# A change to a kernel

A Trainium2 kernel in raw Bass. Each change is traced through the code before it is run; then its result is given, and at the end why.

## The inputs

From the reference program:

~~~python
kernel_name = 'mk_macaron_d4_jaxref_r8_46a4c3'
~~~

The reference program's inputs, by name, type and shape:

~~~text
L0_attn_x: float32 [2, 1024, 128]
L0_attn_log_A: float32 [128]
L0_attn_B_w: float32 [128, 128]
L0_attn_B_b: float32 [128]
L0_attn_C_w: float32 [128, 128]
L0_attn_C_b: float32 [128]
L0_ffn_cn_w1: float32 [128, 128]
L0_ffn_cn_b1: float32 [128]
L0_ffn_cn_w2: float32 [128, 64]
L0_ffn_cn_b2: float32 [64]
L0_ffn_cn_w3: float32 [64, 32]
L0_ffn_cn_b3: float32 [32]
L0_ffn_cn_w4: float32 [32, 1]
L0_ffn_cn_b4: float32 [1]
L0_ffn_gc_w1: float32 [128, 64]
L0_ffn_gc_b1: float32 [64]
L0_ffn_gc_w2: float32 [64, 32]
L0_ffn_gc_b2: float32 [32]
L0_ffn_gc_w3: float32 [32, 1]
L0_ffn_gc_b3: float32 [1]
L0_ffn_adaptive_range: float32 [1]
L1_attn_Wq: float32 [128, 128]
L1_attn_bq: float32 [128]
L1_attn_Wk: float32 [128, 128]
L1_attn_bk: float32 [128]
L1_attn_Wv: float32 [128, 128]
L1_attn_bv: float32 [128]
L1_attn_Wo: float32 [128, 128]
L1_attn_bo: float32 [128]
L1_ffn_router_w: float32 [128, 8]
L1_ffn_up_w: float32 [7, 128, 512]
L1_ffn_gate_w: float32 [7, 128, 512]
L1_ffn_down_w: float32 [7, 512, 128]
L1_ffn_shared_up_w: float32 [128, 512]
L1_ffn_shared_gate_w: float32 [128, 512]
L1_ffn_shared_down_w: float32 [512, 128]
L2_attn_norm_w: float32 [128]
L2_attn_norm_b: float32 [128]
L2_attn_qkv_w: float32 [384, 128]
L2_attn_qkv_b: float32 [384]
L2_attn_proj_w: float32 [128, 128]
L2_attn_proj_b: float32 [128]
L2_ffn_w1_w: float32 [512, 128]
L2_ffn_w1_s: float32 [512]
L2_ffn_w2_w: float32 [512, 128]
L2_ffn_w2_s: float32 [512]
L2_ffn_h1_w: float32 [512, 512]
L2_ffn_h1_s: float32 [512]
L2_ffn_h2_w: float32 [512, 512]
L2_ffn_h2_s: float32 [512]
L2_ffn_w3_w: float32 [128, 512]
L2_ffn_w3_s: float32 [128]
L3_attn_norm1_w: float32 [128]
L3_attn_norm2_w: float32 [128]
L3_attn_g_wq: float32 [128, 128]
L3_attn_g_kv_down: float32 [128, 32]
L3_attn_g_k_up: float32 [32, 32]
L3_attn_g_v_up: float32 [32, 32]
L3_attn_g_wo: float32 [128, 128]
L3_attn_l_wq: float32 [128, 128]
L3_attn_l_wk: float32 [128, 32]
L3_attn_l_wv: float32 [128, 32]
L3_attn_l_wo: float32 [128, 128]
L3_ffn_Wg: float32 [128, 32]
L3_ffn_W1: float32 [32, 128, 64]
L3_ffn_W2: float32 [32, 64, 128]
L3_ffn_W3: float32 [32, 128, 64]
L3_ffn_Ws1: float32 [128, 128]
L3_ffn_Ws2: float32 [128, 128]
L3_ffn_Ws3: float32 [128, 128]
~~~

## The kernel

This version passes the check below. Parts that the changes do not touch are left out, as marked.

~~~python
from contextlib import ExitStack
import numpy as np
import concourse.bass as bass
from concourse import mybir
ALU = mybir.AluOpType
ACT = mybir.ActivationFunctionType
AX = mybir.AxisListType
F32 = mybir.dt.float32
BF16 = mybir.dt.bfloat16
U16 = mybir.dt.uint16
I32 = mybir.dt.int32
P = 128
# ... lines 13 to 16 left out
CH = 512
NC = N // CH
TPC = CH // P
# ... lines 20 to 55 left out
class Core:
    def __init__(self, nc, ctx):
        self.nc, self.ctx = nc, ctx
# ... lines 59 to 66 left out
        self.zero = self.sb(ctx, "zero", [P, 8 * ROW])
# ... lines 68 to 71 left out
        self.psum = ctx.enter_context(nc.psum_tensor("psum", [P, 8, CH], F32))
    def sb(self, ctx, name, shape, dt=F32):
# ... lines 74 to 90 left out
    def constant_products(self, pe, bank, n, at=0, wide=2 * P):
        for _ in range(n):
            pe.matmul(self.psum[:, bank, at:at + wide], self.c("ident"), self.const[:, 0:wide], start=True, stop=True, skip_group_check=True)
# ... lines 94 to 96 left out
class LayerNorm:
    BANKS = (6, 7)
    def __init__(self, core, ctx, tag, banks=BANKS, ahead=0, call=None):
        self.k = core
        self.call = call
        self.banks = banks
# ... lines 103 to 109 left out
        self.xnT_ready = core.sem(ctx, tag + "xnT_ready")
        if call is not None:
            self.joined = core.sem(ctx, tag + "joined")
    def join(self, v, c):
        if self.call is None:
# ... lines 115 to 119 left out
    def statistics(self, v, c):
        k = self.k
        tiles = range(TPC * c, TPC * (c + 1))
        if self.call is not None:
# ... lines 124 to 136 left out
    def vector(self, v):
        self.statistics(v, self.ahead)
        for c in range(self.ahead, NC):
            if c + 1 < NC:
                self.statistics(v, c + 1)
            self.normalise(v, c)
# ... lines 143 to 150 left out
    def tensor(self, pe, c):
        k = self.k
        if c >= 2:
            pe.wait_ge(self.xnT_ready, c - 1)
        for t in range(TPC):
            if c >= self.ahead:
                pe.wait_ge(self.xn_ready, TPC * (c - self.ahead) + t + 1)
            ins = pe.transpose(k.psum[:, self.banks[c % len(self.banks)], t * P:(t + 1) * P], k.xn[:, TPC * c + t, :], k.c("ident"))
        ins.then_inc(self.turned, 1)
    def scalar(self, act, c):
        k = self.k
        act.wait_ge(self.turned, c + 1)
        act.activation(k.xnT[:, c * CH:(c + 1) * CH], k.psum[:, self.banks[c % len(self.banks)], :], ACT.Copy).then_inc(self.xnT_ready, 1)
class Ahead:
    def __init__(self, core, ctx, tag, src, dst, behind=None, rms_eps=None, grow=None, eps=LN_EPS):
# ... lines 166 to 213 left out
class FrontNorm:
    def __init__(self, core, ctx, tag, on_scalar=False, places=PLACES, banks=None, by_vector=()):
        self.k = core
        self.places = places
        self.banks = banks
        self.by_vector = by_vector
        self.minus = core.sb(ctx, tag + "minus", [P, NT]) if on_scalar else None
# ... lines 221 to 224 left out
        self.rstd_ready = core.sem(ctx, tag + "rstd_ready") if on_scalar else self.root_ready
        if on_scalar:
            self.minus_step = core.sem(ctx, tag + "minus_step")
        self.xn_ready = core.sem(ctx, tag + "xn_ready")
        if by_vector:
            self.xn_by_vector = core.sem(ctx, tag + "xn_by_vector")
        self.turned = core.sem(ctx, tag + "turned")
        self.xnT_ready = core.sem(ctx, tag + "xnT_ready")
    def tiles(self, p):
        return range(TPC * self.places[p], TPC * (self.places[p] + 1))
    def source(self, p, i):
        k = self.k
        if self.banks is None:
            return k.x[:, TPC * self.places[p] + i, :]
        return k.psum[:, self.banks[p], i * P:(i + 1) * P]
    def wait_rows(self, eng, p, n=TPC):
        if p in self.by_vector:
            eng.wait_ge(self.xn_by_vector, TPC * self.by_vector.index(p) + n)
# ... lines 243 to 251 left out
    def pool(self, g, p):
# ... lines 253 to 257 left out
        minus = self.minus is not None and p not in self.by_vector
# ... lines 259 to 266 left out
    def vector(self, v, p, from_x=False):
        k = self.k
        v.wait_ge(self.var_ready, TPC * (p + 1))
        v.wait_ge(self.root_ready, p + 1)
        done = self.xn_by_vector if p in self.by_vector else self.xn_ready
        for i, t in enumerate(self.tiles(p)):
            src = k.x[:, t, :] if from_x else self.source(p, i)
            v.tensor_scalar(k.xn[:, t, :], src, k.meanvar[:, t, 0:1], k.rstd[:, t:t + 1],
                            ALU.subtract, ALU.mult).then_inc(done, 1)
    def scalar(self, act, p):
        k = self.k
        act.wait_ge(self.rstd_ready, p + 1)
        for i, t in enumerate(self.tiles(p)):
            act.activation(k.xn[:, t, :], self.source(p, i), ACT.Identity, bias=self.minus[:, t:t + 1],
                           scale=k.rstd[:, t:t + 1]).then_inc(self.xn_ready, 1)
# ... lines 282 to 287 left out
    def copy(self, act, p, bank, total=None):
        k = self.k
        act.wait_ge(self.turned, p + 1)
        act.activation(k.xnT[:, p * CH:(p + 1) * CH], k.psum[:, bank, :], ACT.Copy, accum_out=total).then_inc(self.xnT_ready, 1)
# ... lines 292 to 304 left out
        a, _ = L0_COLS[name]
# ... lines 306 to 308 left out
def later_loads(core, sp, dram, loads, sorted_x, routed_y, cleared, shared_load):
# ... lines 310 to 314 left out
    for call in range(2):
        for rows in (sorted_x[call], routed_y[call][0:sorted_x[call].shape[0], :]):
            K, W = rows.shape[0] // (8 * P), 8 * rows.shape[1]
            zeros = core.zero[:, 0:W].unsqueeze(1).broadcast_to([P, K, W])
            sp.dma_start(rows.rearrange("(k p r) w -> p k (r w)", p=P, r=8), zeros).then_inc(cleared, 16)
def front_stage(core, w0, w0_in, w0_rest, first, later, tag):
# ... lines 321 to 323 left out
    L2_BANK, L3_BANK, CTX_BANK = 4, 6, 7
    TAIL_BANK = (4, 5, 7, 6)
# ... lines 326 to 328 left out
    HALF = P // 2
    def w(name, rows=P):
        a, n = L0_COLS[name]
        return w0[0:rows, a:a + n]
    with ExitStack() as ctx:
# ... lines 334 to 340 stand in the diff
        hid2 = core.sb(ctx, tag + "hid2", [P, NC // 2, CH])
        hid3 = core.sb(ctx, tag + "hid3", [64, NC // 2, CH])
        gate = core.sb(ctx, tag + "gate", [P, NC, CH])
        prod = core.sb(ctx, tag + "prod", [P, NC, CH])
        halves = core.sb(ctx, tag + "halves", [P, NC, CH])
# ... lines 346 to 388 left out
        def latest(eng, cyc, p):
            call, i = divmod(cyc, CYCLES)
            if i == 0:
                eng.wait_ge(norms[2 * call].xnT_ready, p + 1)
# ... lines 393 to 419 left out
        def _(v):
# ... lines 421 to 426 left out
                s.chain(v.tensor_reduce(behind[:, :], core.c("earlier"), AX.X, ALU.add))
# ... lines 428 to 438 left out
            def decay_row():
                v.wait_ge(decay_ready, 1)
                s.chain(v.tensor_scalar(decay[:, :], decay[:, :], 0.5, 0.5, ALU.mult, ALU.add))
                v.tensor_scalar(decays[:, :], core.zero[:, 0:CH], decay[:, 0:1], None, ALU.add).then_inc(decays_ready, 1)
# ... lines 443 to 508 left out
            v.memset(core.zero[:, :], 0.0).then_inc(core.zero_set, 1)
# ... lines 510 to 528 left out
            joined_statistics(2)
            joined_statistics(3)
            scan(0)
            scan(1)
            scanned_statistics(0)
# ... lines 534 to 539 stand in the diff
            norms[2].vector(v, 3)
            shifts(1)
            first_cycle(3)
            middle_cycle(4)
            last_cycle(5)
# ... lines 545 to 552 left out
        def _(pe):
# ... lines 554 to 559 left out
            def layer2(cyc, q):
                for p in (2 * q, 2 * q + 1):
                    pe.wait_ge(hid1_ready, cyc * NC + p + 1)
                    if cyc == CYCLES:
                        pe.wait_ge(kept, TAIL_BANK.index(L2_BANK + q) + 1)
# ... lines 565 to 567 left out
            def layer3(cyc, q):
                a, _ = L0_COLS["cn_w3"]
                pe.wait_ge(hid2_ready, cyc * PAIRS + q + 1)
                if cyc == CYCLES:
                    pe.wait_ge(kept, TAIL_BANK.index(L3_BANK + q) + 1)
                if L3_BANK + q == CTX_BANK:
# ... lines 574 to 582 left out
            def global_layer(call, i):
                name, rows, cols, src = (("gc_w1", 128, 64, ctx_sum), ("gc_w2", 64, 32, g1), ("gc_w3", 32, 128, g2))[i]
                dst = core.psum[0:cols, CTX_BANK, NB * i:NB * (i + 1)]
# ... lines 586 to 589 left out
                pe.wait_ge(norms[2 * call].xnT_ready, NC)
                if call:
                    pe.wait_ge(kept, TAIL_BANK.index(CTX_BANK) + 1)
# ... lines 593 to 619 left out
            def open_with_x(call, p):
                cyc = CYCLES * (call + 1) - 1
                bank = TAIL_BANK[p]
# ... lines 623 to 628 left out
                pe.matmul(core.psum[:, bank, :], core.c("ident"), x_of(p), start=True, stop=False, skip_group_check=True)
            def add_output(cyc, p):
                pe.wait_ge(out_ready, outs(cyc, p))
                for t in range(TPC):
# ... lines 633 to 638 stand in the diff
            def output_bias(p):
                row = w("C_b", 1).unsqueeze(1).broadcast_to([1, TPC, D])
                norms[1].wait_rows(pe, p)
                pe.matmul(core.psum[:, TAIL_BANK[p], :].rearrange("p (t d) -> p t d", d=D), core.c("ones")[0:1, :], row,
                          start=False, stop=False, skip_group_check=True)
            def output_product(p):
                pe.wait_ge(h_ready, p + 1)
                for t in range(TPC):
                    ins = pe.matmul(core.psum[:, TAIL_BANK[p], t * P:(t + 1) * P], h[:, p, t * P:(t + 1) * P], w("C_wT"),
# ... lines 648 to 660 stand in the diff
            head(0)
            cycle(1)
            layer4(1, 1)
            cycle(2)
# ... lines 665 to 670 left out
            open_with_x(0, 1)
            add_output(2, 1)
            open_with_x(0, 2)
            add_output(2, 2)
# ... lines 675 to 694 stand in the diff
            layer1(3, 0)
            layer1(3, 1)
            norms[2].turn(pe, 2, 2)
            norms[2].turn(pe, 3, 3)
# ... lines 699 to 711 left out
            core.constant_products(pe, SCAN_BANK[0], 4)
        @block.scalar
        def _(act):
            def global_net(call, layer):
                act.wait_ge(ctx_pe, 3 * call + layer + 1)
                if layer == 0:
                    ins = act.activation(g1[:, :], core.psum[0:64, CTX_BANK, 0:NB], ACT.Gelu, bias=w("gc_b1", 64), scale=SUMS)
                elif layer == 1:
                    ins = act.activation(g2[:, :], core.psum[0:32, CTX_BANK, NB:2 * NB], ACT.Gelu, bias=w("gc_b2", 32))
                else:
                    act.wait_ge(half_ready, 2)
                    ins = act.activation(gth[:, :], core.psum[:, CTX_BANK, 2 * NB:3 * NB], ACT.Tanh, bias=half_b[:, 1:2], scale=0.5)
# ... lines 724 to 737 left out
            def sums_of(p):
                return ctx_sum[:, p:p + 1]
            def keep(call, p):
                if call == 0:
                    norms[2].wait_rows(act, p)
                else:
                    act.wait_ge(back, NC + LAST.index(p) + 1)
                    if p in NEXT:
                        act.wait_ge(norms[3].var_ready, TPC * (NEXT.index(p) + 1))
                act.activation(x_of(p), core.psum[:, TAIL_BANK[p], :], ACT.Copy).then_inc(kept, 1)
# ... lines 748 to 778 left out
            norms[0].copy(act, 0, 0, sums_of(0))
            norms[0].copy(act, 1, 1, sums_of(1))
            act.wait_ge(w0_in, 16)
            gelu1(0, 0)
            norms[0].copy(act, 2, 2, sums_of(2))
            gelu1(0, 1)
            norms[0].copy(act, 3, 3, sums_of(3))
# ... lines 786 to 791 left out
            norms[1].copy(act, 0, SCAN_BANK[0])
            norms[1].scalar(act, 1)
            input_bias(0)
            norms[1].copy(act, 1, SCAN_BANK[1])
            norms[1].scalar(act, 2)
            input_bias(1)
            norms[1].copy(act, 2, SCAN_BANK[2])
            norms[1].scalar(act, 3)
            input_bias(2)
            norms[1].copy(act, 3, SCAN_BANK[3])
# ... lines 802 to 816 stand in the diff
            cycle(5)
            for p in range(NC):
                keep(1, p)
def top1_stage(core, ahead, w1, w1_in, dram_experts, shared, shared_in, sorted_x, routed_y, cleared, scattered, returned, call, tag, later=False, last_work=None):
    nc = core.nc
    E, HT = 8, 4
# ... lines 823 to 833 left out
    with ExitStack() as ctx:
        ln = LayerNorm(core, ctx, tag, ahead=ahead)
# ... lines 836 to 923 left out
        def _(act):
# ... lines 925 to 953 left out
            if last_work is not None:
                last_work(act)
        @block.tensor
        def _(pe):
            pe.wait_ge(w1_in, 16)
            def logits(c):
                pe.wait_ge(ln.xnT_ready, c + 1)
# ... lines 961 to 969 left out
            def shared_gate(n):
                c, j = divmod(n if n < SHARED else n - BLOCKS, HT)
                xc = core.xnT[:, c * CH:(c + 1) * CH]
                if n == 0:
                    pe.wait_ge(shared_in, 16)
                if n >= 2:
                    pe.wait_ge(silu_ready, n - 1)
                pe.matmul(core.psum[:, GATE[n % 2], :], shared[:, GATE_AT + j * P:GATE_AT + (j + 1) * P], xc, start=True, stop=True).then_inc(gate_pe, 1)
            def shared_upper(n):
                c, j = divmod(n if n < SHARED else n - BLOCKS, HT)
                xc = core.xnT[:, c * CH:(c + 1) * CH]
                if 2 <= n < EARLY + 2:
                    pe.wait_ge(upper_ready, n - 1)
                elif n >= EARLY + 2:
                    hid_done(pe, n - 2)
                pe.matmul(core.psum[:, UP[n % 2], :], shared[:, UP_AT + j * P:UP_AT + (j + 1) * P], xc, start=True, stop=True).then_inc(up_pe, 1)
            def shared_up(n):
                shared_gate(n)
                shared_upper(n)
# ... lines 989 to 1018 left out
            def down(k, e):
                pe.wait_ge(hidT_ready, k + 1)
                pe.wait_ge(out_read, FRONT + k - 1)
                for j in range(HT):
                    ins = pe.matmul(core.psum[:, DOWN[(FRONT + k) % 2], 0:D], block_hidT[:, k % 2, j * P:(j + 1) * P], weights(e, DOWN_AT + j * P, D),
                                    start=(j == 0), stop=(j == HT - 1))
# ... lines 1025 to 1040 stand in the diff
                shared_up(n)
            shared_down(1)
            shared_down(2)
            pe.wait_ge(table_ready, 1)
            pe.wait_ge(experts_in, 16 * (E - 1))
# ... lines 1046 to 1065 left out
            core.constant_products(pe, HIDT, 9 if later else 3)
# ... lines 1067 to 1176 left out
def mlp_stage(core, w2, w2_in, tag, ahead, norms, call=None):
    nc = core.nc
    HT = 4
# ... lines 1180 to 1193 left out
    with ExitStack() as ctx:
        ln = LayerNorm(core, ctx, tag, ahead=ahead, call=call)
# ... lines 1196 to 1256 left out
        def _(act):
# ... lines 1258 to 1268 left out
            def keep(u, p, which, read_by):
                for j in range(HALF):
                    act.wait_ge(product_pe, multiplied(u, p, j))
                    if u and read_by is not None:
                        act.wait_ge(summed, sum_of(u - 1, read_by, j))
                    dst = kept[:, which, j, :] if which < 2 else result(u, HALF + j, 1)
                    act.activation(dst, core.psum[:, BANK_A + j, :], ACT.Copy).then_inc(kept_ready, 1)
            def gelu(u, row, side, which=None):
                scale = ("sh1", "sh2")[u // 2]
                for j in range(HALF):
                    dst = result(u, HALF * row + j, side)
                    if which is None:
# ... lines 1281 to 1286 left out
            for u in range(UNITS):
                keep(u, P1, 0, C11)
                gelu(u, 0, 0, C11)
                keep(u, P6, 1, C21)
                keep(u, P5, 2, None)
# ... lines 1292 to 1295 left out
        def _(pe):
            pe.wait_ge(w2_in, 16)
            ln.tensor(pe, 0)
            for c in range(NC):
                pe.wait_ge(ln.xnT_ready, c + 1)
# ... lines 1301 to 1372 left out
            core.constant_products(pe, BANK_A, 11 if call is not None else 6)
        @block.vector
        def _(v):
# ... lines 1376 to 1379 left out
            if call is not None:
# ... lines 1381 to 1393 left out
            for c in range(NC):
                for j in range(HT):
                    n = c * HT + j
                    if call is not None and n == 1:
                        ln.statistics(v, 2)
                    if call is not None and n == 2:
# ... lines 1400 to 1468 left out
class Norm:
    BANKS = (6, 7)
    def __init__(self, core, ctx, tag, src, dst, rms=False, eps=LN_EPS, ahead=0, grow=None):
# ... lines 1472 to 1480 left out
        self.xnT_ready = core.sem(ctx, tag + "xnT_ready")
# ... lines 1482 to 1500 left out
    def vector(self, v):
        self.statistics(v, self.ahead)
        for c in range(self.ahead, NC):
            if c + 1 < NC:
                self.statistics(v, c + 1)
            self.normalise(v, c)
# ... lines 1507 to 1522 left out
    def tensor(self, pe, c):
        k = self.k
        if c >= 2:
            pe.wait_ge(self.xnT_ready, c - 1)
# ... lines 1527 to 1531 left out
    def scalar(self, act, c, gain=1.0, bias=0.0):
        k = self.k
        act.wait_ge(self.turned, c + 1)
        act.activation(k.xnT[:, c * CH:(c + 1) * CH], k.psum[:, self.BANKS[c % 2], :], ACT.Identity, bias=bias, scale=gain).then_inc(self.xnT_ready, 1)
class Stacks:
    PARTS = 3
    GUARDS = slice(96, 96 + PARTS)
    def __init__(self, core, ctx, tag, sems, scratch, rows, key_shape, ring, ahead, pair=1):
# ... lines 1540 to 1548 left out
    def blank(self, sp, zero, blanked):
        unused = slice(self.PARTS ** 2 * HD, P)
        k = self.ks[unused, :, :, :].rearrange("r s h t -> r (s h t)") if len(self.ks.shape) == 4 else self.ks[unused, :, :].rearrange("r s t -> r (s t)")
        for rows in (self.qs[unused, :, :, :, :].rearrange("r s f h t -> r (s f h t)"), k):
            dst = rows.bitcast(F32).rearrange("r (n c) -> r n c", c=CH)
            sp.dma_start(dst, zero[unused, 0:CH].unsqueeze(1).broadcast_to(dst.shape)).then_inc(blanked, 16)
# ... lines 1555 to 1567 left out
        step, odd = divmod(c, self.pair)
# ... lines 1569 to 1597 left out
    def scalar(self, act, p):
        for i, step in enumerate(self.steps):
            source = self.stacks.last[i]
            if p:
                act.wait_ge(self.rest_ready[i], p)
                source = self.rest[i]
            elif step >= 2:
                act.wait_ge(self.spilled[i][step % 2], 16 * (self.stacks.PARTS, self.stacks.pair)[i] * (step // 2))
            act.activation(self.parts[i][:, p, step % 2, :], source, ACT.Copy).then_inc(self.part_ready[i], 1)
    def vector(self, v, p):
        for i, step in enumerate(self.steps):
            v.wait_ge(self.part_ready[i], p)
            if p > 1:
                v.wait_ge(self.rest_ready[i], p - 1)
            v.tensor_tensor(self.rest[i], self.stacks.last[i] if p == 1 else self.rest[i], self.parts[i][:, p - 1, step % 2, :],
                            ALU.subtract).then_inc(self.rest_ready[i], 1)
# ... lines 1614 to 1618 left out
class Split:
# ... lines 1620 to 1652 left out
    def sync_all(self, sp):
        half = NC // NB
        self.stacks.blank(sp, self.k.zero, self.blanked)
# ... lines 1656 to 1662 left out
class BankSplit:
    PARTS = 3
    def __init__(self, core, ctx, tag, banks, stacks):
        self.k, self.banks, self.stacks = core, banks, stacks
# ... lines 1667 to 1675 left out
    def part(self, act, step, p, i):
# ... lines 1677 to 1682 left out
        act.activation(self.parts[i][:, p, step % 2, :], self.banks[i][step % 2], ACT.Copy).then_inc(self.part_ready[i], 1)
    def subtract(self, pe, step, p, i):
        n = self.banks[i][step % 2].shape[0]
        pe.wait_ge(self.part_ready[i], self.PARTS * step + p)
        pe.matmul(self.banks[i][step % 2], self.minus[0:n, 0:n], self.parts[i][:, p - 1, step % 2, :], start=False, stop=True,
# ... lines 1688 to 1690 left out
    def sync_all(self, sp):
        half = NC // NB
        self.stacks.blank(sp, self.k.zero, self.blanked)
# ... lines 1694 to 1714 left out
    def scalar(self, act):
        act.wait_ge(self.w3_in, 16)
        for f, name in enumerate(("cos", "sin")):
            for g in range(GROUP):
                dst = self.wide[:, f, :, g * GROUP * HD:(g + 1) * GROUP * HD].rearrange("p k (d h) -> p k d h", h=GROUP)
                src = self.w(name).rearrange("p (k d) -> p k d", d=HD).unsqueeze(3).broadcast_to([P, self.TILES, HD, GROUP])
                act.activation(dst, src, ACT.Copy).then_inc(self.wide_ready, 1)
def rope_project_stage(core, w3, w3_in, rope, v_all, stacks, tag):
# ... lines 1723 to 1730 left out
    with ExitStack() as ctx:
        ln = LayerNorm(core, ctx, tag, banks=(NORM_BANK, V_BANK, NORM_BANK, NORM_BANK))
# ... lines 1733 to 1757 left out
        def _(pe):
            def product(c, n):
                i, turned = ORDER[n]
                pe.wait_ge(ln.xnT_ready, c + 1)
# ... lines 1762 to 1766 left out
            def values(c):
                pe.wait_ge(ln.xnT_ready, 2 if c == 0 else c + 1)
# ... lines 1769 to 1773 left out
            for i in range(2):
                pe.matmul(totals[i], core.zero[0:1, 0:P], core.zero[0:1, 0:CH], start=True, stop=True).then_inc(seeded, 1)
# ... lines 1776 to 1790 left out
            pe.wait_ge(ln.xnT_ready, NC - 1)
# ... lines 1792 to 1803 left out
            core.constant_products(pe, NORM_BANK, 8)
# ... lines 1805 to 1884 left out
def attend_guarded_stage(core, late_load, masks, masks_in, v_all, stacks, ones, w_out, w_out_in, b_out, out, tag, norms):
# ... lines 1886 to 1893 left out
    LAG = 2
    SLOTS = 3
    MAX_BANK = (3, 4, 5)
    O_BANK = (6, 7)
# ... lines 1898 to 1947 left out
    with ExitStack() as ctx:
# ... lines 1949 to 2064 left out
        def _(pe):
            pe.wait_ge(masks_in, 16)
            pe.wait_ge(w_out_in, 16)
            pe.matmul(core.psum[:, O_BANK[1], 0:D], b_out[0], b_out[1], start=True, stop=True).then_inc(bias_pe, 1)
            def bank_of(i):
                if i >= len(MAX_BANK):
                    pe.wait_ge(max_read, i - len(MAX_BANK) + 1)
# ... lines 2072 to 2077 stand in the diff
                last = hi == (qt + 1) * P
                for k, hh in enumerate(range(h0, h0 + heads)):
                    end = k == heads - 1
                    ins = by_quarters(pe, bank[:, k * wide:(k + 1) * wide], qs[0:ROWS, n % RING, qt // KPH, hh, qt % KPH * P:(qt % KPH + 1) * P], ks[0:ROWS, n % RING, hh, lo:hi],
                                      start=k == 0, stop=end and not last)
# ... lines 2083 to 2097 left out
            def scores(n, u):
# ... lines 2099 to 2105 left out
                if count >= SLOTS:
                    pe.wait_ge(probs_ready, count - SLOTS + 1)
                bank = core.psum[:, count % SLOTS, :]
# ... lines 2109 to 2170 left out
            core.constant_products(pe, MAX_BANK[0], 3)
            for b in range(BLOCKS - LAG, BLOCKS):
                values(GROUPS - 1, b)
            core.constant_products(pe, MAX_BANK[0], 1)
            turn(GROUPS - 1, 1)
            core.constant_products(pe, MAX_BANK[0], 1)
            pe.wait_ge(o_ready, 2 * GROUPS)
            project_turn(NC - 1, O_BANK[1])
            core.constant_products(pe, MAX_BANK[0], 1)
            project(NC - 1, O_BANK[0])
        @block.scalar
        def _(act):
            def exps(n, u):
# ... lines 2184 to 2189 left out
                src = core.psum[:, count % SLOTS, 0:heads * wide].rearrange("p (h q) -> p h q", q=wide)
# ... lines 2191 to 2284 left out
def attend_causal_stage(core, masks, masks_in, v_all, stacks, w_out, w_out_in, out, tag, norms):
# ... lines 2286 to 2292 left out
    LAG = 2
    SLOTS = 3
    O_BANK = (6, 7)
# ... lines 2296 to 2312 left out
    with ExitStack() as ctx:
# ... lines 2314 to 2319 left out
        keep = core.sb(ctx, tag + "keep", [P, P])
# ... lines 2321 to 2371 left out
        def _(pe):
            pe.wait_ge(w_out_in, 16)
            def scores(n, u):
# ... lines 2375 to 2379 left out
                if count >= SLOTS:
                    pe.wait_ge(probs_ready, count - SLOTS + 1)
                for hh in range(h0, h0 + heads):
                    bank, off = place(hh, heads, wide, count % SLOTS)
                    end = hh == h0 + heads - 1 or place(hh + 1, heads, wide, count % SLOTS)[0] != bank
# ... lines 2385 to 2444 left out
            core.constant_products(pe, 0, 1)
            turn(GROUPS - 1, 1)
            core.constant_products(pe, 0, 1)
            pe.wait_ge(o_ready, 2 * GROUPS)
# ... lines 2449 to 2455 stand in the diff
                b, h0, heads = units[u]
                half, kt, at, wide, diagonal = blocks[b]
                count = n * UNITS + u
                if u == first_unit[b] and n * BLOCKS + b >= PROBS:
                    act.wait_ge(pv_pe, n * BLOCKS + b - PROBS + 1)
                act.wait_ge(score_pe, count + 1)
                at_bank = 2 * (count % SLOTS)
# ... lines 2463 to 2484 left out
        def _(v):
# ... lines 2486 to 2490 left out
            def mask_probs(n, b):
                v.wait_ge(probs_ready, n * UNITS + first_unit[b + 1])
                part = probs[:, (n * BLOCKS + b) % PROBS, :, 0:P]
                v.tensor_tensor(part, part, keep[:, :].unsqueeze(1).broadcast_to([P, G, P]), ALU.mult).then_inc(masked, 1)
# ... lines 2495 to 2505 left out
            v.tensor_scalar(keep[:, :], mask("past_query"), -1.0, None, ALU.is_ge).then_inc(keep_ready, 1)
# ... lines 2507 to 2541 left out
def attend_band_stage(core, masks, masks_in, v_all, stacks, window, w_out, w_out_in, out, also, tag):
# ... lines 2543 to 2550 left out
    REACH = SUB + window
# ... lines 2552 to 2556 left out
    LAG = 2
    SLOTS = 2
    TURN_BANK, Y_BANK, O_BANK = 4, 5, 6
    PROJECT = {GPB * UNITS + 1: 0, GPB * UNITS + 4: 1}
    with ExitStack() as ctx:
# ... lines 2562 to 2567 left out
        keep = core.sb(ctx, tag + "keep", [P, REACH])
# ... lines 2569 to 2613 left out
        def _(pe):
            def scores(step):
# ... lines 2616 to 2618 left out
                if step >= SLOTS:
                    pe.wait_ge(probs_ready, step - SLOTS + 1)
                for i in range(PER_UNIT):
                    for j in range(4):
# ... lines 2623 to 2625 left out
                        dst = core.psum[rows, step % SLOTS * PER_UNIT + i, 0:WIDE].rearrange("p (h q) -> p h q", q=REACH)
# ... lines 2627 to 2665 left out
            def project(c, bank):
                pe.wait_ge(oT_ready, c + 1)
                for t in range(TPC):
                    ins = pe.matmul(core.psum[:, bank, t * P:(t + 1) * P], core.xnT[:, c * CH + t * P:c * CH + (t + 1) * P], w_out, start=True, stop=True)
                ins.then_inc(y_pe, 1)
# ... lines 2671 to 2676 stand in the diff
                    values(step - LAG)
                if u == 0 and n:
                    turn(n - 1, 0)
                if u == 2 and n:
                    turn(n - 1, 1)
                if step in PROJECT:
                    c = PROJECT[step]
                    pe.wait_ge(o_ready, 2 * GPB - 1 + c)
                    project_turn(c, TURN_BANK)
# ... lines 2686 to 2696 left out
            project_turn(NC - 2, TURN_BANK)
# ... lines 2698 to 2704 left out
        def _(act):
# ... lines 2706 to 2714 left out
            for step in range(STEPS):
# ... lines 2716 to 2719 left out
                src = core.psum[:, step % SLOTS * PER_UNIT:(step % SLOTS + 1) * PER_UNIT, 0:WIDE]
# ... lines 2721 to 2727 left out
                if step - 1 in PROJECT:
                    copy_turned(PROJECT[step - 1], TURN_BANK)
            copy_o(GROUPS - 1, 1)
            copy_turned(NC - 2, TURN_BANK)
            copy_turned(NC - 1, 0)
        @block.vector
        def _(v):
# ... lines 2735 to 2752 left out
            for j in range(SUBS):
                rows = slice(SUB * j, SUB * (j + 1))
                v.tensor_scalar(keep[rows, :], masks[rows, a + SUB * j:a + SUB * j + REACH], -1.0, None, ALU.is_ge).then_inc(keep_ready, 1)
# ... lines 2756 to 2758 left out
            for step in range(STEPS):
# ... lines 2760 to 2762 left out
                v.tensor_tensor(part, part, keep[:, :].unsqueeze(1).broadcast_to([P, PER_UNIT * G, REACH]), ALU.mult).then_inc(masked, 1)
# ... lines 2764 to 2776 left out
def channels_stage(core, w4, w4_in, xr, tag, norms):
# ... lines 2778 to 2780 left out
    S_BANK, M_BANK = (4, 5), (6, 7)
# ... lines 2782 to 2784 left out
    with ExitStack() as ctx:
        last = LayerNorm(core, ctx, tag + "x_", ahead=NC - 1)
        ln = Norm(core, ctx, tag, core.xn, xr, ahead=NC - 1)
# ... lines 2788 to 2824 left out
        def _(pe):
            pe.wait_ge(w4_in, 16)
            def score(t):
                pe.wait_ge(qk_ready, t + 1)
                ins = pe.matmul(core.psum[:, S_BANK[t // KT], 0:D], qk[:, t, 0, :], qk[:, t, 1, :], start=t % KT == 0, stop=t % KT == KT - 1)
                if t % KT == KT - 1:
# ... lines 2831 to 2836 stand in the diff
                if c >= 2:
                    pe.wait_ge(v_ready, c - 1)
                pe.matmul(core.psum[:, 2 + c % 2, :], w("vT"), core.xnT[:, c * CH:(c + 1) * CH], start=True, stop=True).then_inc(v_pe, 1)
                for t in range(TPC * c, TPC * (c + 1)):
# ... lines 2841 to 2847 left out
            for b in range(NB):
                pe.wait_ge(prob_ready, b + 1)
                pe.matmul(core.psum[:, M_BANK[b], 0:D], prob[:, b, :], w("projT"), start=True, stop=True).then_inc(mixed_pe, 1)
# ... lines 2851 to 2860 left out
            core.constant_products(pe, S_BANK[0], 3)
        @block.scalar
        def _(act):
# ... lines 2864 to 2868 left out
            for b in range(NB):
                act.wait_ge(most_ready, b + 1)
                act.activation(prob[:, b, :], core.psum[:, S_BANK[b], 0:D], ACT.Exp, bias=most[:, b:b + 1], scale=SCALE,
                               accum_out=total[:, b:b + 1]).then_inc(exps, 1)
            for b in range(NB):
                act.wait_ge(mixed_pe, b + 1)
                act.activation(mixed[:, b, :], core.psum[:, M_BANK[b], 0:D], ACT.Copy).then_inc(mixed_ready, 1)
        @block.vector
        def _(v):
# ... lines 2878 to 2889 left out
            for b in range(NB):
                v.wait_ge(score_pe, b + 1)
                s.chain(v.tensor_reduce(most[:, b:b + 1], core.psum[:, S_BANK[b], 0:D], AX.X, ALU.max))
# ... lines 2893 to 2908 left out
def top4_stage(core, ahead, w5, w5_in, dram_experts, dram_factor, tag, norm=None, last_work=None, dram_out=None):
# ... lines 2910 to 2915 left out
    LAG = EARLY - NC
# ... lines 2917 to 2920 left out
    SLOTS, FACTORS, PRODS, HIDS = 6, 3, LAG + 2, 4
    LOGITS, RANKS, TOTALS, TURNED = 3, 3, 2, 2
    def g_bank(n):
        return 4 + 2 * (n % 2)
# ... lines 2925 to 2933 left out
    with ExitStack() as ctx:
        ln = LayerNorm(core, ctx, tag, banks=(0, 1), ahead=ahead)
# ... lines 2936 to 2947 left out
        before = core.sb(ctx, tag + "before", [P, P])
# ... lines 2949 to 2951 left out
        slot = core.sb(ctx, tag + "slot", [P, SLOTS, 3, P])
# ... lines 2953 to 2970 left out
        slot_in = [core.sem(ctx, f"{tag}slot_in{s}") for s in range(SLOTS)]
# ... lines 2972 to 2982 left out
        if dram_out is not None:
            stored = core.sem(ctx, tag + "stored")
        if last_work is not None:
# ... lines 2986 to 3010 left out
        def _(sp):
            def weights(pair):
                if pair >= SLOTS:
                    sp.wait_ge(down_pe, (pair - SLOTS + 2) * NC)
                sp.dma_start(slot[:, pair % SLOTS, :, :], dram_experts[pair]).then_inc(slot_in[pair % SLOTS], 16)
# ... lines 3016 to 3022 left out
            for pair in range(SLOTS):
# ... lines 3024 to 3031 left out
            for pair in range(PAIRS):
                if pair + FACTORS < PAIRS:
                    factors(pair + FACTORS)
                if pair + SLOTS < PAIRS:
                    weights(pair + SLOTS)
            if dram_out is not None:
                out = dram_out.rearrange("(t p) d -> p t d", p=P)
# ... lines 3039 to 3043 left out
        def _(act):
            def evacuate(n):
# ... lines 3046 to 3048 left out
                act.activation(silu[:, n % 2, :], core.psum[:, g_bank(n), :], ACT.Silu).then_inc(silu_ready, 1)
# ... lines 3050 to 3066 left out
            if last_work is not None:
                last_work(act, wide_made)
        @block.tensor
        def _(pe):
            pe.wait_ge(w5_in, 16)
            wa, wn = L3_COLS["router"]
            def logits(c):
                pe.wait_ge(ln.xnT_ready, c + 1)
# ... lines 3075 to 3090 left out
            def up(n):
                c, pair = chunk_of(n), pair_of(n)
                sl = shared[:, :, :] if pair < 0 else slot[:, pair % SLOTS, :, :]
                if n == 0:
                    pe.wait_ge(shared_in, 16)
                elif c == 0:
                    pe.wait_ge(slot_in[pair % SLOTS], 16 * (pair // SLOTS + 1))
# ... lines 3098 to 3100 left out
                pe.matmul(core.psum[:, g_bank(n), :], sl[:, 0, :], xc, start=True, stop=True).then_inc(gate_pe, 1)
# ... lines 3102 to 3106 left out
            def down(n):
# ... lines 3108 to 3111 left out
                else:
                    pe.wait_ge(hid_ready, n - NC + 1)
                    left, weights = hid[:, n % HIDS, :], slot[:, pair % SLOTS, 2, :]
                for t in range(TPC):
                    ins = pe.matmul(core.psum[:, c, t * P:(t + 1) * P], left[:, t * P:(t + 1) * P], weights,
                                    start=pair < 0 and t == 0, stop=False, skip_group_check=True)
                ins.then_inc(down_pe, 1)
# ... lines 3119 to 3124 stand in the diff
            ln.tensor(pe, 2)
            logits(1)
            up(1)
            ln.tensor(pe, 3)
            logits(2)
# ... lines 3130 to 3133 left out
            pe.wait_ge(ln.xnT_ready, NC)
# ... lines 3135 to 3155 left out
            if dram_out is None:
                core.constant_products(pe, g_bank(0), 3)
# ... lines 3158 to 3160 left out
            v.tensor_tensor(before[:, :], core.c("earlier"), core.c("ones"), ALU.subtract).then_inc(before_set, 1)
# ... lines 3162 to 3241 left out
class TurnTable:
# ... lines 3243 to 3245 left out
    def __init__(self, core, ctx, tag, w5, kind):
        self.src = w5[:, L3_COLS[kind + "cos"][0]:L3_COLS[kind + "cos"][0] + 2 * self.TILES * HD]
        self.turn_by = core.sb(ctx, tag + "turn_by", [P, 2, self.TILES, HD * GROUP])
        self.table = core.sb(ctx, tag + "table", [P, self.TILES, 2, self.QK])
    def scalar(self, act, wide_made, nth):
        wide, n = self.turn_by, 2 * self.TILES * HD
        by_tile = self.src.unsqueeze(2).broadcast_to([P, n, GROUP])
        act.activation(wide[:, :, :, :].rearrange("p f k (d h) -> p (f k d) h", h=GROUP), by_tile, ACT.Copy).then_inc(wide_made, 1)
        act.wait_ge(wide_made, nth)
        for f in range(2):
            dst = self.table[:, :, f, :].rearrange("p k (g r) -> p k g r", r=HD * GROUP)
            act.activation(dst, wide[:, f, :, :].unsqueeze(2).broadcast_to([P, self.TILES, self.HN // GROUP, HD * GROUP]), ACT.Copy)
def gqa_project_stage(core, w5, w5_in, table, v_all, stacks, xr, kind, tag):
# ... lines 3259 to 3267 left out
    with ExitStack() as ctx:
        if kind == "g":
# ... lines 3270 to 3279 left out
        sp_ = BankSplit(core, ctx, tag, [[core.psum[0:n, bank, :] for bank in banks] for n, banks in ((D, (4, 6)), (PAIR * VW, (5, 7)))], stacks)
        stacks.last = [sp_.banks[0][(NC - 1) % 2], sp_.banks[1][(NC // PAIR - 1) % 2]]
        both = core.sb(ctx, tag + "both", [P, TPC, 2, QK])
# ... lines 3283 to 3297 left out
        if kind == "g":
# ... lines 3299 to 3308 left out
        QKV_BANK, Q_BANK, K_BANK = (0, 1, 2, 3), (4, 6), (5, 7)
# ... lines 3310 to 3312 left out
        def _(g):
            sp_.pool(g)
            ln.pool(g)
            if kind == "g":
# ... lines 3317 to 3326 left out
        def _(pe):
            pe.wait_ge(w5_in, 16)
            if kind == "g":
                pe.transpose(core.psum[0:LATENT, DOWN_BANK, 0:P], w("g_down"), core.c("ident")).then_inc(down_pe, 1)
                ln.tensor(pe, 0)
                pe.wait_ge(down_ready, 1)
                a = L3_COLS["g_k"][0]
# ... lines 3334 to 3339 stand in the diff
                pe.matmul(core.psum[:, QKV_BANK[t % TPC], 0:WIDE], core.xnT[:, t * P:(t + 1) * P], weights, start=True, stop=True).then_inc(qkv_pe, 1)
            def project(c):
                for t in range(TPC * c, TPC * (c + 1)):
                    project_tile(t)
            def turn(c):
# ... lines 3345 to 3347 left out
                if c == 1:
                    pe.wait_ge(ln.xnT_ready, NC)
# ... lines 3350 to 3367 left out
            if kind == "l":
                ln.tensor(pe, 0)
            ln.tensor(pe, 1)
            if kind == "g":
# ... lines 3372 to 3385 left out
            for c in range(1, NC - 1):
                subtract(c, 1)
                if c == NC - 2:
                    core.constant_products(pe, QKV_BANK[0], 4, CH - P, P)
                subtract(c, 2)
# ... lines 3391 to 3396 stand in the diff
            gain = w("norm1" if kind == "g" else "norm2")
            def values(k):
                t = 2 * k
                act.wait_ge(turned_by, k + 1)
                bank = QKV_BANK[t % TPC]
# ... lines 3402 to 3419 left out
            if kind == "g":
# ... lines 3421 to 3428 left out
            if kind == "l":
# ... lines 3430 to 3454 left out
            act.activation(early[:, :], core.zero[:, 0:1], ACT.Exp)
        @block.vector
        def _(v):
# ... lines 3458 to 3462 left out
            def products(c, k):
# ... lines 3464 to 3467 left out
                bank = QKV_BANK[2 * k]
# ... lines 3469 to 3517 left out
def build(nc, dram, dram_out):
    with ExitStack() as ctx:
        core = Core(nc, ctx)
# ... lines 3521 to 3534 left out
        scratch = [nc.dram_tensor("scratch_q", (NB, HALVES, GPB * HD, Split.PARTS, GROUP * CH), BF16, kind="Internal").ap(),
                   nc.dram_tensor("scratch_k", (Split.PARTS, NB, P, T), BF16, kind="Internal").ap()]
        scratch3 = [scratch[0], nc.dram_tensor("scratch_k3", (Split.PARTS, NB, 4 * HD, T), BF16, kind="Internal").ap()]
# ... lines 3538 to 3545 left out
        sorted_x = [nc.dram_tensor(f"sorted_x{call}", ((BLOCKS + 2) * P, ROW), F32, kind="Internal").ap() for call in range(2)]
        routed_y = [nc.dram_tensor(f"routed_y{call}", (N + P + BLOCKS * P, D), F32, kind="Internal").ap() for call in range(2)]
        cleared = core.weight_sem(ctx, "cleared")
        core.routed_in = [core.weight_sem(ctx, f"routed_in{c}") for c in range(NC)]
        core.x_in = [core.weight_sem(ctx, f"x_in{c}") for c in range(NC)]
        core.ident_in = core.weight_sem(ctx, "ident_in")
        core.const_in = core.weight_sem(ctx, "const_in")
        w0_rest = core.weight_sem(ctx, "w0_rest")
        shared_in = core.weight_sem(ctx, "shared_in")
        core.doubled = core.weight_sem(ctx, "doubled")
        core.zero_set = core.weight_sem(ctx, "zero_set")
        core.mhalf_set = core.weight_sem(ctx, "mhalf_set")
        core.numbered = core.weight_sem(ctx, "numbered")
# ... lines 3559 to 3580 left out
        factors = nc.dram_tensor("factors", (32, N), F32, kind="Internal").ap()
        xr = core.sb(ctx, "gl_xr", [P, NT, D])
        tables = {kind: TurnTable(core, ctx, kind + "p_", w5, kind) for kind in "gl"}
        def latent_norm(ctx):
            return Ahead(core, ctx, "gp_n_", core.x, xr, grow=1.0 + RMS_EPS, eps=LN_EPS * RMS_EPS)
        def both_tables(act, wide_made):
            for i, kind in enumerate("gl"):
                tables[kind].scalar(act, wide_made, i + 1)
# ... lines 3589 to 3591 left out
        for kind in "gl":
            with ExitStack() as actx:
                v_all = core.sb(actx, kind + "_v_all", [P, NT, 32])
                tag, ring = (("ga_", 3), ("la_", 4))[kind == "l"]
                stacks = Stacks(core, actx, tag, sems[tag], scratch3, (P, 2 * 4 * HD), [T], ring, 1, pair=2)
                gqa_project_stage(core, w5, w5_in, tables[kind].table, v_all, stacks, xr, kind, kind + "p_")
                if kind == "g":
# ... lines 3599 to 3601 left out
        top4_stage(core, 0, w5, w5_in, dram["experts3"], factors, "t2_", dram_out=dram_out)
# ... lines 3603 to 3636 left out
        both = np.concatenate([w, shared[None]])
# ... lines 3638 to 3698 left out
def kernel(**inputs):
# ... lines 3700 to 3703 left out
    dram = {k[:-5]: nc.dram_tensor(k, v.shape, mybir.dt.from_np(v.dtype), kind="ExternalInput").ap() for k, v in arrays.items()}
    out = nc.dram_tensor("out_dram", (NB, T, D), F32, kind="ExternalOutput").ap()
# ... lines 3706 to 3708 left out
~~~

## The check

Each version is built for the chip and then run in the instruction-level simulator with its race detector on. The run must end, and the outputs must be finite and agree with the reference within bounds. A version can fail by a data race, a semaphore race, a deadlock, NaN or inf, wrong values, a read of memory that it has not written, or a refusal by the build. The simulator fills memory that was never written with NaN and refuses most reads of bytes that still belong to an earlier tile. The race detector takes semaphore waits and drains, with what follows from them, as order. Queue order serves between TensorE's matmuls and transposes, except in the row-tile case below; on another engine it does not order a compute instruction's write after an earlier compute instruction's read, whatever the distance. It also counts as data races, when nothing orders them, two engines on one PSUM bank and 32-partition quadrant, reads included; two matmuls from different row tiles of one tiling mode into one bank and quadrant; and two Pool instructions in which different Q7 cores both read or both write the same 16 partitions, the cores being counted from each operand's start partition. A wait on an engine's compute instruction covers its earlier compute instructions. Most reads of SBUF or PSUM bytes last written under another tensor's name are refused, padding included.

## Change 1, to the kernel above

~~~diff
--- before.py
+++ after.py
@@ -334,7 +334,7 @@
         NEXT = (0, 2)
         norms = [FrontNorm(core, ctx, tag + "n0_"),
                  FrontNorm(core, ctx, tag + "n1_", on_scalar=True, banks=TAIL_BANK),
-                 FrontNorm(core, ctx, tag + "n2_", on_scalar=True, banks=TAIL_BANK, by_vector=(2, 3)),
+                 FrontNorm(core, ctx, tag + "n2_", on_scalar=True, banks=TAIL_BANK, by_vector=(1, 2, 3)),
                  FrontNorm(core, ctx, tag + "n3_", places=[PLACES[p] for p in NEXT], banks=[TAIL_BANK[p] for p in NEXT])]
         half = core.sb(ctx, tag + "half", [P, P])
         hid1 = core.sb(ctx, tag + "hid1", [P, NC, CH])
@@ -534,6 +534,7 @@
             scan(2)
             scanned_statistics(1)
             scan(3)
+            norms[2].vector(v, 1)
             scanned_statistics(2)
             scanned_statistics(3)
             norms[2].vector(v, 2)
@@ -633,6 +634,9 @@
                     ins = pe.matmul(core.psum[:, TAIL_BANK[p], t * P:(t + 1) * P], out(p)[:, t * P:(t + 1) * P], half[:, :],
                                     start=False, stop=True, skip_group_check=True)
                 ins.then_inc(back, 1)
+            def zero_products(n):
+                for _ in range(n):
+                    pe.matmul(core.psum[:, CTX_BANK, 0:2 * P], core.zero[:, 0:P], core.zero[:, P:3 * P], start=True, stop=True)
             def input_product(p):
                 pe.wait_ge(norms[1].xnT_ready, p + 1)
                 pe.matmul(core.psum[:, SCAN_BANK[p], :], w("B_wT"), out(p), start=True, stop=True).then_inc(bx_pe, 1)
@@ -648,13 +652,14 @@
                                     start=False, stop=True, skip_group_check=True)
                 ins.then_inc(y_pe, 1)
             pe.wait_ge(core.zero_set, 1)
-            for _ in range(5):
-                pe.matmul(core.psum[:, CTX_BANK, 0:2 * P], core.zero[:, 0:P], core.zero[:, P:3 * P], start=True, stop=True)
+            zero_products(6)
             pe.wait_ge(core.ident_in, 16)
             norms[0].turn(pe, 0, 0)
+            zero_products(1)
             pe.wait_ge(w0_in, 16)
             layer1(0, 0)
             norms[0].turn(pe, 1, 1)
+            zero_products(1)
             layer1(0, 1)
             norms[0].turn(pe, 2, 2)
             norms[0].turn(pe, 3, 3)
@@ -675,20 +680,20 @@
             open_with_x(0, 3)
             add_output(2, 3)
             norms[1].turn(pe, 0, SCAN_BANK[0])
+            output_bias(0)
             input_product(0)
             norms[1].turn(pe, 1, SCAN_BANK[1])
+            output_bias(1)
             input_product(1)
             norms[1].turn(pe, 2, SCAN_BANK[2])
-            output_bias(0)
             output_product(0)
             input_product(2)
+            output_bias(2)
             norms[1].turn(pe, 3, SCAN_BANK[3])
-            output_bias(1)
             output_product(1)
             input_product(3)
-            output_bias(2)
+            output_bias(3)
             output_product(2)
-            output_bias(3)
             norms[2].turn(pe, 0, 0)
             output_product(3)
             norms[2].turn(pe, 1, 1)
@@ -802,15 +807,14 @@
             input_bias(3)
             norms[2].scalar(act, 0)
             norms[2].copy(act, 0, 0, sums_of(0))
-            norms[2].scalar(act, 1)
             norms[2].copy(act, 1, 1, sums_of(1))
+            keep(0, 0)
             gelu1(3, 0)
-            keep(0, 0)
             gelu1(3, 1)
+            norms[2].copy(act, 2, 2, sums_of(2))
             keep(0, 1)
-            norms[2].copy(act, 2, 2, sums_of(2))
+            norms[2].copy(act, 3, 3, sums_of(3))
             keep(0, 2)
-            norms[2].copy(act, 3, 3, sums_of(3))
             keep(0, 3)
             head(3)
             cycle(4)
@@ -1025,16 +1029,19 @@
                 ins.then_inc(down_pe, 1)
             ln.tensor(pe, 0)
             ln.tensor(pe, 1)
+            pe.wait_ge(ln.xnT_ready, 1)
+            shared_gate(0)
+            shared_upper(0)
             logits(0)
             logits(1)
             ln.tensor(pe, 2)
             ln.tensor(pe, 3)
             logits(2)
             logits(3)
-            shared_gate(0)
+            shared_gate(1)
             ranks()
-            shared_upper(0)
-            for n in range(1, 2 * HT):
+            shared_upper(1)
+            for n in range(2, 2 * HT):
                 shared_up(n)
             shared_down(0)
             for n in range(2 * HT, SHARED):
@@ -2072,6 +2079,8 @@
                 return core.psum[:, MAX_BANK[i % len(MAX_BANK)], :]
             def max_unit(i, n, unit):
                 qt, lo, hi, h0, heads = unit
+                if 3 <= i < 12:
+                    core.constant_products(pe, SLOTS - 1, 1)
                 pe.wait_ge(stack_in[n % RING], STACK * (n // RING + 1))
                 bank = bank_of(i)
                 wide = hi - lo
@@ -2449,7 +2458,7 @@
             project_turn(NC - 1, O_BANK[1])
             core.constant_products(pe, 0, 1)
             project(NC - 1, O_BANK[0])
-            core.constant_products(pe, 0, 1)
+            core.constant_products(pe, 0, 3)
         @block.scalar
         def _(act):
             def exps(n, u):
@@ -2671,6 +2680,8 @@
             for step in range(STEPS):
                 n, u = divmod(step, UNITS)
                 scores(step)
+                if step == 0:
+                    core.constant_products(pe, TURN_BANK, 2)
                 if step == LAG:
                     core.constant_products(pe, TURN_BANK, 4)
                 if step >= LAG:
@@ -2831,6 +2842,8 @@
                     ins.then_inc(score_pe, 1)
             ln.tensor(pe, 0)
             for c in range(NC):
+                if c + 1 == NC - 1:
+                    core.constant_products(pe, M_BANK[0], 5)
                 if c + 1 < NC:
                     ln.tensor(pe, c + 1)
                 pe.wait_ge(ln.xnT_ready, c + 1)
@@ -3119,6 +3132,8 @@
             if dram_out is not None:
                 core.constant_products(pe, g_bank(0), 7)
             ln.tensor(pe, 0)
+            if dram_out is not None:
+                core.constant_products(pe, g_bank(0), 2)
             ln.tensor(pe, 1)
             logits(0)
             up(0)
@@ -3334,6 +3349,8 @@
                 pe.matmul(core.psum[:, UP_BANK, 0:3 * VW], down_turned[:, :], w5[0:LATENT, a:a + 3 * VW], start=True, stop=True).then_inc(up_pe, 1)
             def project_tile(t):
                 pe.wait_ge(ln.xnT_ready, t // TPC + 1)
+                if t >= TPC and t % 2 == 0:
+                    core.constant_products(pe, QKV_BANK[0], 2, CH - P, P)
                 if t >= TPC:
                     pe.wait_ge(turned_by, (t - TPC) // 2 + 1)
                     pe.wait_ge(v_ready, (t - TPC) // 2 + 1)
@@ -3391,6 +3408,7 @@
                 if c == NC - 2:
                     core.constant_products(pe, QKV_BANK[0], 6, CH - P, P)
                 turn(c + 1)
+            core.constant_products(pe, QKV_BANK[0], 3 if kind == "l" else 1, CH - P, P)
         @block.scalar
         def _(act):
             act.wait_ge(w5_in, 16)
~~~

### Trace

**Step 1. The hunks, in order.**
- `norms[2]` gets `by_vector=(1, 2, 3)`; touches `xn_by_vector`, `xn_ready`, `rstd_ready`.
- The vector queue gains `norms[2].vector(v, 1)` after `scan(3)`; reads PSUM bank `TAIL_BANK[1]` = 5, writes `xn` tiles of chunk 1.
- `zero_products(n)` is defined; 5 products become 6, plus 1 and 1, into `CTX_BANK` = 7.
- `output_bias(p)` moves earlier for each p; banks 4, 5, 7, 6.
- On ACT, `norms[2].scalar(act, 1)` goes, and the `keep`, `copy` and `gelu1` calls are reordered.
- `top1_stage`: gate 0 and upper 0 move ahead of `logits(0)`; gate 1 moves ahead of `ranks()`.
- `attend_guarded_stage`: one product into bank 2 for 3 <= i < 12.
- `attend_causal_stage`: the final products into bank 0 go from 1 to 3.
- `attend_band_stage`: 2 products into bank 4 at step 0.
- `channels_stage`: 5 products into `M_BANK[0]` = 6 when `c + 1 == NC - 1`.
- `top4_stage`: 2 products into `g_bank(0)` = 4.
- `gqa_project_stage`: products into columns 128..383 of bank 0, before tile pairs and at the end.

**Step 2. Counts of `xn_by_vector`.** `wait_rows` waits for `TPC * self.by_vector.index(p) + n`. With TPC = 4 the full counts are 4 for p = 1, 8 for p = 2 and 12 for p = 3. The vector calls come in the order 1, 2, 3, so these match. `xn_ready` now comes only from p = 0 on ACT and reaches 4. In `pool`, `minus` becomes false for p = 1, and the only remaining printed reader of `rstd_ready` is `scalar(act, 0)`, which waits for 1. The pool lines that increment `root_ready` are left out.

**Step 3. Can `vector(v, 1)` hang or race?** It waits for `var_ready` 8 and `root_ready` 2. Statistics for chunk 1 precede it on the same queue. It reads bank 5, which ACT overlaps only through `keep(0, 1)`; that call runs `norms[2].wait_rows(act, p)`, hence waits for 4. The old `xn` rows of chunk 1 were read by `norms[1].turn(pe, 1, ...)`, which precedes `output_product(1)` and its `y_pe` increment. The wait on `y_pe` inside the scanned statistics is left out. No printed line opposes this order.

**Step 4. The ACT order.** `keep(0, 0)` needs `xn_ready` 4, supplied by the preceding `norms[2].scalar(act, 0)`. The sequence of keeps is still 0, 1, 2, 3, so `TAIL_BANK.index(...) + 1` still names the right `kept` value. `copy(act, 2, 2)` needs `turned` 3, which needs PE's turn 2, which needs `xn_by_vector` 8; PE first passes layer 1 of chunks 0 and 1, needing copies 0 and 1, both ahead of it on ACT. There is no cycle.

**Step 5. `output_bias` earlier.** Could it overwrite a bank ACT still reads? Bias p accumulates in `TAIL_BANK[p]`, and the ACT read that makes `xn` p comes from that bank. `norms[1].wait_rows(pe, p)` stands in front, and `turn(pe, p)` is already issued. The bank was opened by `open_with_x` with `start=True`, and each bias still precedes its product, so the sum is unchanged.

**Step 6. `zero_products`.** Bank 7 has no other printed use before the first `global_layer`, which is on the same queue. `core.zero` is covered by `pe.wait_ge(core.zero_set, 1)`.

**Step 7. `top1_stage`.** The added wait `ln.xnT_ready >= 1` covers `xc` for n = 0, and `shared_gate(0)` waits for `shared_in`. Neither n = 0 nor n = 1 has a reuse wait, and each uses its own slot of `GATE` and `UP`. The values of `GATE`, `UP`, the logits bank and the rank bank are left out, so overlap with norm banks 6 and 7 stays open.

**Step 8. The attention stages.** In the guarded one, score slots are banks 0 to 2, and bank 2 is safe only if scores have not begun by unit 11; the loop is left out. The causal product repeats into bank 0 where a product already stood. In the band stage bank 4 is the turn bank, and `project_turn(c, TURN_BANK)` comes much later than step 0.

**Step 9. `channels_stage`: which data sits in bank 6?** `ln = Norm(...)` has `BANKS = (6, 7)`, and its `scalar` reads `self.BANKS[c % 2]`. With NC = 4 (four entries in `TAIL_BANK`, indexed over `range(NC)`), PE runs by hand:
- before the loop: `ln.tensor(pe, 0)` to bank 6;
- c = 0: tensor 1 to bank 7, then waits `xnT_ready` 1;
- c = 1: tensor 2 to bank 6 after `xnT_ready` 1, then waits `xnT_ready` 2, then the v product into bank 3 and the chunk 1 tiles;
- c = 2: `c + 1 == NC - 1`, so five products go into bank 6, columns 0..255, and only then tensor 3 and `pe.wait_ge(ln.xnT_ready, 3)`.

Bank 6 therefore holds transposed chunk 2 when the products are issued.

**Step 10. Does anything order ACT's read of chunk 2 first?** That read is `act.activation(k.xnT..., k.psum[:, self.BANKS[c % 2], :], ...)`, releasing `xnT_ready` 3. PE has waited only for 2. `v_ready` is waited on only for c >= 2, after the products. `score` waits on `qk_ready`, whose producer is left out; an increment by ACT after its third norm copy would close this, but no printed line shows that. ACT's copy itself waits only for `turned` 3, so nothing printed keeps it away from the products. The PSUM page of the Trainium skill says TensorE writing while ScalarE reads one bank and quadrant is a collision, not arbitrated. If the products win, chunk 2 is also replaced by constants.

**Step 11. The remaining places.** In `top4_stage`, `g_bank(0)` = 4 is outside norm banks (0, 1), and 7 products already precede there. In `gqa_project_stage`, the first added products run at t = 4 before `turned_by` and `v_ready` waits; they write columns 128..383 of bank 0, where tile 0's result may still be read by `products` and `values`. `project_tile` first passes `ln.xnT_ready` 2 only, so whether earlier waits cover those readers rests on left-out lines. This is a second place of the same kind.

**Step 12. Weighing.** The front stage's counts close. The firmest fault is the bank 6 write in `channels_stage`, with the unguarded bank 0 products as another suspect. Both would appear as an unordered PE write against a reader of the same PSUM bank, and the detector should report that before values are compared. The forecast is a data race, with the left-out `qk_ready` producer as the main doubt.

Verdict before the run: it fails with a data race (chance of passing: 17 in 100).

### Result

The version failed with a data race.

~~~text
PsumBankConflict: PSUM bank conflict (core 0): PE WRITE(psum) and the earlier Activation READ(psum) both use PSUM bank 6, partitions 0-31, and nothing orders them: the earlier instruction is Activation instruction #707 and engine PE is only synchronized with Activation instructions through #705.
Prior Instruction I-15681 : ACT Activation wait:S[h_turned]>=3 out=[dt.float32@xnT_set+1024:[[2048, 128], [1, 512]]] in=[dt.float32@psum_set+3072:[[4096, 128], [1, 512]], dt.float32@w4_set+898:[[899, 128], [1, 1]], dt.float32@w4_set+897:[[899, 128], [1, 1]], 0] func=ActivationFunctionType.Identity  update:S[h_xnT_ready]++1
Current Instruction I-15582 :  PE Matmult out=[dt.float32@psum_set+3072:[[4096, 128], [1, 256]]] in=[dt.float32@const_set:[[544, 128], [1, 256]], dt.float32@const_set:[[544, 128], [1, 128]]] start_tensor_calc=True stop_tensor_calc=True tile_size=(128, 128) tile_position=(0, 0) 
~~~

## Trying a fix

Steps 9 and 10 found it: Activation #707, waiting `h_turned` 3, reads bank 6; PE knows Activation only through #705. The products need `ln.xnT_ready` 3 first. Step 11's slip is mended too: at t = 6, bank 0 holds tile 4, whose readers the waits never cover.

~~~diff
--- before.py
+++ after.py
@@ -2844,4 +2844,5 @@
             for c in range(NC):
                 if c + 1 == NC - 1:
+                    pe.wait_ge(ln.xnT_ready, c + 1)
                     core.constant_products(pe, M_BANK[0], 5)
                 if c + 1 < NC:
@@ -3350,9 +3351,9 @@
             def project_tile(t):
                 pe.wait_ge(ln.xnT_ready, t // TPC + 1)
-                if t >= TPC and t % 2 == 0:
-                    core.constant_products(pe, QKV_BANK[0], 2, CH - P, P)
                 if t >= TPC:
                     pe.wait_ge(turned_by, (t - TPC) // 2 + 1)
                     pe.wait_ge(v_ready, (t - TPC) // 2 + 1)
+                    if t % 2 == 0:
+                        core.constant_products(pe, QKV_BANK[t % TPC], 2, 0, P)
                 pe.matmul(core.psum[:, QKV_BANK[t % TPC], 0:WIDE], core.xnT[:, t * P:(t + 1) * P], weights, start=True, stop=True).then_inc(qkv_pe, 1)
             def project(c):
~~~

At c = 2 the new wait is for 3, which the third norm copy supplies from transposes already issued at c = 1, so bank 6 is free and no cycle arises. In `project_tile` the products now go into the bank that the next matmul overwrites, behind the same waits. No count changes. The doubt is another unordered bank use in the later attention or `top4_stage` blocks, hidden so far by the first stop; their left-out lines limit confidence. Chance of passing: 82 in 100.

The patched version passed the check.

The pass confirms that the wait for `xnT_ready` 3 cures the fault on bank 6, though the patched version was not run on a chip. It gives up the overlap of chunk 3's transposes with chunk 2's copy. "whose readers the waits never cover" goes too far: the waits for 3 at t = 8 cover `values(2)`, which reads tile 4's bank. The `project_tile` hunk, tested only together with the other, rests partly on left-out readers and `WIDE`.

## Why change 1 failed

Two engines on one PSUM bank and quadrant need an order; the message and the Trainium skill's page on PSUM both say so. Before the change, the next printed TensorE write to bank 6 after chunk 2's transposes was the product into `M_BANK[0]`, which comes after this loop and so past the wait for `xnT_ready` 3. That page makes a TensorE write beside a ScalarE read a hardware collision in which the read mostly returns wrong data, so a run on a chip in which the two overlap would be harmed too.

The trace in hindsight. The forecast was right. Steps 9 and 10 decided it, naming the bank, the chunk and the missing wait. The result settles their doubt: no left-out `qk_ready` producer orders the pair.

Step 1 and step 11 are false in "columns 128..383": `CH - P, P` gives `at` 384 and `wide` 128, so columns 384..511. Step 10 is false in "chunk 2 is also replaced by constants": the products cover columns 0..255, half of the bank's 512. Step 8 is too strict in "only if scores have not begun": the product into bank 2 is also safe once PE has waited for the last read of what that bank holds.

Step 11's second fault is likely, but no run tested it alone. Its readers are partly left out, and the patched version moves those products behind the `turned_by` and `v_ready` waits. Steps 3, 7 and 8 rested partly on left-out lines.

To carry over. When filler matmuls are added to a PSUM bank, list every other name for that bank in the stage, norm banks included. Check that the waits PE has already passed, with what follows from them, cover every earlier access by another engine to that bank and quadrant, and that nothing the filler overwrites is still to be read.
